# A change to a kernel

A Trainium2 kernel in Tile for eight cores. Each change is traced through the code before it is run; then its result is given, and at the end why.

## The inputs

From the reference program:

~~~python
kernel_name = 'mk_adaln_d1_jaxref_r4_a2eb44'
~~~

The reference program's inputs, by name, type and shape, before any split over the cores:

~~~text
L0_attn_x: bfloat16 [8, 1024, 256]
L0_attn_wq: bfloat16 [256, 256]
L0_attn_aq: bfloat16 [16, 256]
L0_attn_bq: bfloat16 [256, 16]
L0_attn_wk: bfloat16 [256, 256]
L0_attn_ak: bfloat16 [16, 256]
L0_attn_bk: bfloat16 [256, 16]
L0_attn_wv: bfloat16 [256, 256]
L0_attn_av: bfloat16 [16, 256]
L0_attn_bv: bfloat16 [256, 16]
L0_attn_wo: bfloat16 [256, 256]
L0_attn_ao: bfloat16 [16, 256]
L0_attn_bo: bfloat16 [256, 16]
L0_ffn_Wg: bfloat16 [4, 256]
L0_ffn_bg: bfloat16 [4]
L0_ffn_Wi: bfloat16 [1024, 256]
L0_ffn_Wo: bfloat16 [256, 1024]
L0_ffn_A: bfloat16 [4, 4, 256]
L0_ffn_B: bfloat16 [4, 1024, 4]
L0_c: bfloat16 [8, 256]
L0_wmod: bfloat16 [256, 1536]
~~~

## The kernel

This version passes the check below.

~~~python
import concourse.bass as bass
from concourse import mybir
BF = mybir.dt.bfloat16
F32 = mybir.dt.float32
ALU = mybir.AluOpType
AF = mybir.ActivationFunctionType
AX = mybir.AxisListType
PSUM = bass.MemoryType.PSUM
CW = 256
ORDER = (1, 0, 2, 3)
FIN = [(2, 3), (0, 1), (4, 5), (6,), (7,)]
SHIFT = 40.0
LAG = 2
def input_shard_spec():
    b = ("core_a", "core_b", "hbm")
    return {"L0_attn_x": (b, None, None), "L0_c": (b, None)}
def kernel(tc, ins, outs):
    nc = tc.nc
    out = outs[0]
    x = ins["L0_attn_x"]
    ctxs = []
    def pool(*a, **k):
        p = tc.tile_pool(*a, **k)
        ctxs.append(p)
        return p.__enter__()
    cst = pool(name="cst", bufs=1)
    big = pool(name="big", bufs=1)
    wk_ = pool(name="work", bufs=2)
    pp = pool(name="pp", bufs=20)
    ps_c = pool(name="ps_c", bufs=1, space=PSUM)
    ps_a = pool(name="ps_a", bufs=7, space=PSUM)
    pe_cols = [0]
    def width(o):
        n = 1
        for d in o.shape[1:]:
            n *= d
        return n
    def mm(o, **k):
        pe_cols[0] += width(o)
        return nc.tensor.matmul(o, **k)
    def tr(o, i, idn):
        pe_cols[0] += width(o)
        return nc.tensor.transpose(o, i, idn)
    xs = big.tile([128, 8, 256], BF, name="xs")
    def ldx(a, b):
        nc.sync.dma_start(out=xs[:, a:b, :], in_=x[:, a * 128:b * 128].rearrange("o (t p) d -> p (o t) d", p=128))
    c2 = cst.tile([2, 128], BF, name="c2")
    wmod = big.tile([128, 2, 1536], BF, name="wmod")
    wsrc = ins["L0_wmod"].rearrange("(k p) n -> p k n", p=128)
    wraw = {n: big.tile([128, 2, 256], BF, name="w" + n) for n in "qkvo"}
    Aall = cst.tile([128, 256], BF, name="Aall")
    Ball = cst.tile([128, 2, 4, 32], BF, name="Ball")
    warm = cst.tile([1, 8], F32, name="warm")
    ones = cst.tile([128, 512], BF, name="ones")
    ident = cst.tile([128, 128], BF, name="ident")
    zer = cst.tile([128, 240], BF, name="zer")
    nc.vector.memset(zer[:], 0.0)
    nc.vector.memset(Ball[:], 0.0)
    nc.vector.memset(warm[:], 0.0)
    nc.vector.memset(ones[:], 1.0)
    nc.vector.memset(Aall[:], 0.0)
    nc.gpsimd.affine_select(out=ident[:], in_=ones[:, 0:128], compare_op=ALU.is_equal, fill=0.0, base=0,
                            pattern=[[-1, 128]], channel_multiplier=1)
    def lda(n, eng):
        i = "qkvo".index(n)
        eng.dma_start(out=Aall[32 * i:32 * i + 16, :], in_=ins["L0_attn_a" + n][:, :])
    def ldb(n, eng):
        i = "qkvo".index(n)
        eng.dma_start(out=Ball[:, :, i, 0:16], in_=ins["L0_attn_b" + n].rearrange("(t p) r -> p t r", p=128))
    def ldw(n):
        nc.sync.dma_start(out=wraw[n][:], in_=ins["L0_attn_w" + n].rearrange("(t p) d -> p t d", p=128))
    ldx(2, 4)
    nc.sync.dma_start(out=c2[:], in_=ins["L0_c"].rearrange("o (k p) -> (o k) p", k=2))
    ldb("q", nc.scalar)
    ldb("k", nc.scalar)
    nc.scalar.activation(warm[:], warm[:], AF.Exp)
    ldb("v", nc.scalar)
    ldb("o", nc.scalar)
    nc.sync.dma_start(out=wmod[:, :, 0:512], in_=wsrc[:, :, 0:512])
    ldw("q")
    lda("q", nc.sync)
    ldw("k")
    lda("k", nc.sync)
    ldx(0, 2)
    ldw("v")
    lda("v", nc.sync)
    ldx(4, 8)
    lda("o", nc.sync)
    ldw("o")
    nc.sync.dma_start(out=wmod[:, :, 512:1536], in_=wsrc[:, :, 512:1536])
    WiS = big.tile([128, 8, 256], BF, name="WiS")
    nc.sync.dma_start(out=WiS[:], in_=ins["L0_ffn_Wi"].rearrange("(p j) d -> p j d", j=8))
    WoS = big.tile([128, 2, 1024], BF, name="WoS")
    nc.sync.dma_start(out=WoS[:], in_=ins["L0_ffn_Wo"].rearrange("(t p) f -> p t f", p=128))
    GA = cst.tile([128, 256], BF, name="GA")
    nc.gpsimd.memset(GA[:], 0.0)
    nc.sync.dma_start(out=GA[0:4, :], in_=ins["L0_ffn_Wg"][:, :])
    nc.sync.dma_start(out=GA[4:20, :], in_=ins["L0_ffn_A"].rearrange("e r d -> (e r) d"))
    Bf = cst.tile([128, 4, 8, 4], BF, name="Bf")
    nc.sync.dma_start(out=Bf[:], in_=ins["L0_ffn_B"].rearrange("e (p j) r -> p e j r", j=8))
    bgb = cst.tile([128, 4], BF, name="bgb")
    nc.sync.dma_start(out=bgb[:], in_=ins["L0_ffn_bg"][:].partition_broadcast(128))
    pj = cst.tile([128, 4], F32, name="pj")
    pmask = cst.tile([128, 2], F32, name="pmask")
    nc.gpsimd.memset(pj[:], 1.0)
    nc.gpsimd.affine_select(out=pj[:], in_=pj[:], pattern=[[-32, 4]], compare_op=ALU.is_ge, fill=0.0, base=0,
                            channel_multiplier=1)
    nc.gpsimd.affine_select(out=pj[:], in_=pj[:], pattern=[[32, 4]], compare_op=ALU.is_ge, fill=0.0, base=15,
                            channel_multiplier=-1)
    nc.vector.tensor_reduce(pmask[:, 0:1], pj[:], AX.X, ALU.add)
    nc.vector.tensor_scalar(pmask[:, 1:2], pmask[:, 0:1], -1.0, 1.0, ALU.mult, ALU.add)
    thr = cst.tile([128, 4, 4], F32, name="thr")
    nc.vector.memset(thr[:], 1.2e-38)
    for e in range(1, 4):
        nc.vector.memset(thr[:, e, 0:e], 0.0)
    mhalf = cst.tile([128, 2], F32, name="mhalf")
    nc.vector.memset(mhalf[:], -0.5)
    V = big.tile([128, 8, 16, 17], BF, name="V")
    lo_t = [cst.tile([128, len(f), 128], BF, name=f"lo{i}") for i, f in enumerate(FIN)]
    Bp2 = [cst.tile([128, 8, 128], BF, name=f"Bp2{i}") for i in range(2)]
    sT = cst.tile([128, 2, 2], BF, name="sT")
    def mk_silu():
        th = cst.tile([2, 128], F32, name="th")
        nc.scalar.activation(th[:], c2[:], AF.Tanh, scale=0.5)
        sl = cst.tile([2, 128], F32, name="sl")
        nc.vector.scalar_tensor_tensor(sl[:], th[:], 1.0, c2[:], ALU.add, ALU.mult)
        sl2 = cst.tile([2, 2, 128], BF, name="sl2")
        nc.vector.tensor_scalar(sl2[:, 0, :], sl[:], 0.5, None, ALU.mult)
        nc.vector.scalar_tensor_tensor(sl2[:, 1, :], sl[:], 0.5, sl2[:, 0, :], ALU.mult, ALU.subtract)
        sT_ps = ps_a.tile([128, 4], BF, name="sT_ps", tag="a")
        for hl in range(2):
            tr(sT_ps[:, 2 * hl:2 * hl + 2], sl2[:, hl, :], ident[0:2, 0:2])
        nc.vector.tensor_copy(sT[:], sT_ps[:].rearrange("p (a b) -> p a b", a=2))
    modc = cst.tile([128, 8], F32, name="modc")
    def mod_cols(first, col0):
        ps = ps_a.tile([128, 4], F32, name="modps", tag="a")
        for jj in range(2):
            for dt in range(2):
                for k in range(2):
                    for hl in range(2):
                        mm(ps[:, 2 * jj + dt:2 * jj + dt + 1],
                                         lhsT=wmod[:, k, (first + jj) * 256 + dt * 128:(first + jj) * 256 + dt * 128 + 128],
                                         rhs=sT[:, hl, k:k + 1], start=(k + hl == 0), stop=(k + hl == 2))
        nc.vector.tensor_copy(modc[:, col0:col0 + 2], ps[:, 0:2])
        nc.vector.tensor_scalar(modc[:, col0 + 2:col0 + 4], ps[:, 2:4], 1.0, None, ALU.add)
    hT = big.tile([128, 2, 1024], BF, name="hT")
    h2T = big.tile([128, 2, 1024], BF, name="h2T")
    x2 = big.tile([128, 8, 256], F32, name="x2")
    def ln_stats(src, ts):
        n = len(ts)
        mv = wk_.tile([128, 2, 2], F32, name="mv", bufs=4)
        for i, t in enumerate(ts):
            st = wk_.tile([128, 6], F32, name="st", bufs=4)
            nc.vector.bn_stats(st[:], src[:, t, :])
            nc.vector.bn_aggr(mv[:, i, :], st[:])
        ve = wk_.tile([128, 2], F32, name="ve", bufs=4)
        nc.gpsimd.tensor_scalar(ve[:, 0:n], mv[:, 0:n, 1], 1.0, 1e-5, ALU.mult, ALU.add)
        rs = wk_.tile([128, 2], F32, name="rs", bufs=4)
        nc.gpsimd.tensor_tensor(rs[:, 0:n], ve[:, 0:n], mhalf[:, 0:n], ALU.pow)
        return mv, rs
    def ln_norm(src, ts, mv, rs):
        xn = wk_.tile([128, 2, 256], BF, name="xn", bufs=4)
        for i, t in enumerate(ts):
            nc.vector.tensor_scalar(xn[:, i, :], src[:, t, :], mv[:, i, 0:1], rs[:, i:i + 1], ALU.subtract, ALU.mult)
        return xn
    def ln_tr(xn, ts, dst, mcol, act=False):
        n = len(ts)
        if act:
            pst = [ps_a.tile([128, 256], BF, name="lnps", tag="a") for _ in range(2)]
        else:
            ps = ps_a.tile([128, 2, 256], BF, name="lnps", tag="a")
            pst = [ps[:, dt] for dt in range(2)]
        for dt in range(2):
            for i in range(n):
                tr(pst[dt][:, i * 128:(i + 1) * 128], xn[:, i, dt * 128:(dt + 1) * 128], ident[:])
        for dt in range(2):
            sc, bi = modc[:, mcol + 2 + dt:mcol + 3 + dt], modc[:, mcol + dt:mcol + dt + 1]
            o = dst[:, dt, ts[0] * 128:(ts[-1] + 1) * 128]
            if act and dt == 1:
                nc.scalar.activation(o, pst[dt][:, 0:128 * n], AF.Identity, scale=sc, bias=bi)
            else:
                nc.vector.tensor_scalar(o, pst[dt][:, 0:128 * n], sc, bi, ALU.mult, ALU.add)
    Bt = cst.tile([128, 256], BF, name="Bt")
    WT = {}
    def mk_bt(lo, hi):
        bt_ps = ps_a.tile([128, 256], BF, name="bt_ps", tag="a")
        for ot in range(2):
            tr(bt_ps[lo:hi, ot * 128:(ot + 1) * 128],
                                Ball[:, ot, lo // 32:hi // 32].rearrange("p a b -> p (a b)"), ident[:])
        nc.scalar.mul(Bt[lo:hi], bt_ps[lo:hi], 1.0 / 16.0)
    def mkw(n):
        i = "qkvo".index(n)
        ps = ps_a.tile([128, 2, 256], F32, name="wps", tag="a")
        for dt in range(2):
            for ot in range(2):
                mm(ps[:, dt, ot * 128:(ot + 1) * 128], lhsT=wraw[n][:, ot, dt * 128:(dt + 1) * 128],
                                 rhs=ident[:], start=(dt + ot == 0), stop=False)
        for dt in range(2):
            mm(ps[:, dt, :], lhsT=Aall[32 * i:32 * i + 16, dt * 128:(dt + 1) * 128],
                             rhs=Bt[32 * i:32 * i + 16, :], start=False, stop=(dt == 1))
        WT[n] = big.tile([128, 2, 256], BF, name="WT" + n)
        return ps
    qT = big.tile([128, 2, 1024], BF, name="qT")
    kX = [big.tile([128, 2, 1024], BF, name=f"kX{i}") for i in range(2)]
    def proj(n, c, pro=False):
        sl_ = slice(c * CW, (c + 1) * CW)
        if n == "k" and pro:
            p = [ps_a.tile([128, 256], F32, name="kp", tag="a") for _ in range(2)]
            for mt in range(2):
                for k in range(2):
                    mm(p[mt][:], lhsT=WT[n][:, k, mt * 128:(mt + 1) * 128], rhs=hT[:, k, sl_], start=(k == 0), stop=(k == 1))
            for par in range(2):
                nc.vector.tensor_scalar(kX[par][:, 0, sl_], p[0][:], pmask[:, par:par + 1], None, ALU.mult)
                nc.scalar.activation(kX[par][:, 1, sl_], p[1][:], AF.Copy, scale=pmask[:, par:par + 1])
            return
        p = ps_a.tile([128, 2, 256], F32, name=n + "p", tag="a")
        for mt in range(2):
            for k in range(2):
                if n == "v":
                    mm(p[:, mt, :], lhsT=hT[:, k, c * CW + mt * 128:c * CW + (mt + 1) * 128],
                                     rhs=WT["v"][:, k, :], start=(k == 0), stop=(k == 1))
                else:
                    mm(p[:, mt, :], lhsT=WT[n][:, k, mt * 128:(mt + 1) * 128],
                                     rhs=hT[:, k, sl_], start=(k == 0), stop=(k == 1))
        if n == "q":
            if pro:
                nc.scalar.copy(qT[:, :, sl_], p[:])
            else:
                nc.vector.tensor_copy(qT[:, :, sl_], p[:])
        elif n == "k" and not pro:
            kf = wk_.tile([128, 2, 256], BF, name="kf")
            nc.vector.tensor_copy(kf[:], p[:])
            for par in range(2):
                nc.gpsimd.tensor_scalar(kX[par][:, :, sl_], kf[:], pmask[:, par:par + 1], None, ALU.mult)
        else:
            nc.vector.tensor_copy(V[:, 2 * c:2 * c + 2, :, 0:16], p[:].rearrange("p t (h d) -> p t h d", d=16))
    def g_proj(c):
        ts = (2 * c, 2 * c + 1)
        mv, rs = ln_stats(xs, ts)
        yield
        yield
        xn = ln_norm(xs, ts, mv, rs)
        yield
        ln_tr(xn, ts, hT, 0)
        yield
        proj("k", c)
        yield
        proj("q", c)
        yield
        proj("v", c)
        yield
    quads = []
    for c in ORDER:
        for t in (2 * c, 2 * c + 1):
            order = [t] + list(range(t))
            for n, kb in enumerate(order):
                quads.append((t, kb, n == 0, n == len(order) - 1))
    Sx, Px, cns, cxs = {}, {}, {}, [None]
    def q_scores(u):
        t, kb, first, last = quads[u]
        Sx[u] = [ps_a.tile([128, 2, 2, 128], F32, name="S", tag="a") for _ in range(4)]
        for mt in range(2):
            for par in range(2):
                for j in range(4):
                    r = slice(32 * j, 32 * j + 32)
                    nc.tensor.matmul(Sx[u][j][:, mt, par, :], lhsT=kX[par][r, mt, kb * 128:(kb + 1) * 128],
                                     rhs=qT[r, mt, t * 128:(t + 1) * 128], start=True, stop=True)
    def q_exp(u):
        t, kb, first, last = quads[u]
        S = Sx.pop(u)
        Px[u] = []
        for j in range(4):
            P = pp.tile([128, 4, 128], BF, name="P")
            Px[u].append(P)
            nc.scalar.activation(P[:], S[j][:].rearrange("p m r q -> p (m r) q"), AF.Exp, scale=0.25, bias=-SHIFT)
            if kb == t:
                nc.gpsimd.affine_select(out=P[:], in_=P[:], pattern=[[0, 4], [1, 128]],
                                        compare_op=ALU.is_ge, fill=0.0, base=0, channel_multiplier=-1)
    def q_pv(u):
        t, kb, first, last = quads[u]
        Ps = Px.pop(u)
        if first:
            cxs[0] = ps_c.tile([128, 512], F32, name="cx")
        cx = cxs[0][:, 0:272].rearrange("p (j m r e) -> p j m r e", j=4, m=2, r=2)
        for j in range(4):
            for m in range(2):
                for par in range(2):
                    i = 2 * m + par
                    nc.tensor.matmul(cx[:, j, m, par, :], lhsT=Ps[j][:, i, :], rhs=V[:, kb, 8 * m + 2 * j + par, :],
                                     start=(first and j + i == 0), stop=(last and j + i == 6), skip_group_check=True)
        if last:
            rc = wk_.tile([128, 4, 2, 2], F32, name="rc")
            nc.vector.reciprocal(rc[:], cx[:, :, :, :, 16])
            cn = cns[t] = wk_.tile([128, 2, 4, 2, 16], BF, name="cn", bufs=4)
            for m in range(2):
                nc.vector.tensor_tensor(cn[:, m], cx[:, :, m, :, 0:16],
                                        rc[:, :, m].unsqueeze(3).to_broadcast([128, 4, 2, 16]), ALU.mult)
            for i, f in enumerate(FIN):
                if f[-1] == t:
                    gens.append(g_finish(i))
    gsb = cst.tile([128, 2, 256], F32, name="gsb")
    WiT = big.tile([128, 2, 8, 128], BF, name="WiT")
    WoT = big.tile([128, 8, 256], BF, name="WoT")
    GAT = cst.tile([128, 2, 20], BF, name="GAT")
    BT = [big.tile([128, 8, 128], BF, name=f"BT{i}") for i in range(2)]
    flock = []
    half = [0]
    done = set()
    def g_prep():
        mod_cols(3, 4)
        srep = cst.tile([128, 2, 2, 128], BF, name="srep")
        nc.gpsimd.tensor_copy(srep[:], sT[:].unsqueeze(3).to_broadcast([128, 2, 2, 128]))
        yield
        yield
        graw = cst.tile([128, 512], F32, name="graw")
        for i, j in enumerate((2, 5)):
            gp = ps_a.tile([128, 256], F32, name="gp", tag="a")
            for k in range(2):
                for hl in range(2):
                    mm(gp[:], lhsT=srep[:, hl, k, :], rhs=wmod[:, k, j * 256:(j + 1) * 256],
                       start=(k + hl == 0), stop=(k + hl == 2))
            nc.vector.tensor_copy(graw[:, i * 256:(i + 1) * 256], gp[:])
            yield
        gm = cst.tile([128, 512], F32, name="gm")
        sg = cst.tile([128, 512], F32, name="sg")
        nc.vector.tensor_scalar(sg[:], graw[:], 0.0, 2.0, ALU.is_ge, ALU.mult)
        nc.vector.scalar_tensor_tensor(gm[:], graw[:], -1.0, graw[:], ALU.mult, ALU.max)
        nc.vector.tensor_scalar(gm[:], gm[:], 0.25, None, ALU.max)
        nc.vector.scalar_tensor_tensor(gsb[:].rearrange("p a b -> p (a b)"), sg[:], -1.0, gm[:], ALU.add, ALU.mult)
        yield
        ps = mkw("o")
        nc.vector.tensor_tensor(WT["o"][:], ps[:], gsb[:, 0:1, :].to_broadcast([128, 2, 256]), ALU.mult)
        done.add("out")
        yield
        for k in range(2):
            ps = ps_a.tile([128, 8, 128], BF, name="wips", tag="a")
            for j in range(8):
                tr(ps[:, j, :], WiS[:, j, k * 128:(k + 1) * 128], ident[:])
            nc.vector.tensor_copy(WiT[:, k], ps[:])
            yield
        ps = ps_a.tile([128, 2, 128], BF, name="gaps", tag="a")
        for k in range(2):
            tr(ps[:, k, :], GA[:, k * 128:(k + 1) * 128], ident[:])
        nc.vector.tensor_copy(GAT[:], ps[:, :, 0:20])
        Bs = Bf[:].rearrange("p e j r -> p j e r")
        v4 = lambda i, o0: Bp2[i][:, :, o0:o0 + 16].rearrange("p j (e r) -> p j e r", r=4)
        nc.gpsimd.tensor_copy(v4(0, 0), Bs)
        nc.gpsimd.tensor_copy(v4(1, 16), Bs)
        nc.gpsimd.tensor_scalar(v4(1, 0), Bs, -1.0, None, ALU.mult)
        yield
        for jh in range(2):
            ps = ps_a.tile([128, 4, 256], BF, name="wops", tag="a")
            for j in range(4):
                for t in range(2):
                    src = WoS[:, t, :].rearrange("p (q j) -> p j q", j=8)[:, jh * 4 + j, :]
                    tr(ps[:, j, t * 128:(t + 1) * 128], src, ident[:])
            nc.vector.tensor_tensor(WoT[:, jh * 4:(jh + 1) * 4, :], ps[:], gsb[:, 1:2, :].to_broadcast([128, 4, 256]), ALU.mult)
            yield
        for i in range(2):
            ps = ps_a.tile([128, 8, 128], BF, name="btps", tag="a")
            for j in range(8):
                tr(ps[:, j, :], Bp2[i][:, j, :], ident[:])
            nc.vector.tensor_copy(BT[i][:], ps[:])
            yield
        done.add("ffn")
    every = [big.tile([128, 8, 256 * len(f)], BF, name=f"ev{i}") for i, f in enumerate(FIN)]
    obs = [big.tile([128, len(f), 256], BF, name=f"ob{i}") for i, f in enumerate(FIN)]
    def dummy(n, w=512):
        d = ps_a.tile([128, 512], F32, name="warmup", tag="a")
        for _ in range(n):
            mm(d[:, 0:w], lhsT=ones[:, 0:128], rhs=ones[:, 0:w], start=True, stop=True)
    def g_finish(fi):
        ts = FIN[fi]
        n = len(ts)
        W = 128 * n
        tsl = slice(ts[0], ts[-1] + 1)
        hs = slice(ts[0] * 128, (ts[-1] + 1) * 128)
        tail = fi == len(FIN) - 1
        yield
        if not tail:
            yield
        while "out" not in done:
            yield
        cT = wk_.tile([128, 2, 256], BF, name="cT")
        ps2 = ps_a.tile([128, 2, 2, 128], BF, name="cps2", tag="a")
        for i, t in enumerate(ts):
            for k in range(2):
                tr(ps2[:, k, i, :], cns[t][:, k].rearrange("p j r d -> p (j r d)"), ident[:])
        nc.vector.tensor_copy(cT[:, :, 0:W], ps2[:, :, 0:n].rearrange("p k t q -> p k (t q)"))
        if tail:
            dummy(2)
        yield
        op = ps_a.tile([128, 2, 256], F32, name="op", tag="a")
        for i in range(n):
            for k in range(2):
                mm(op[:, i, :], lhsT=cT[:, k, i * 128:(i + 1) * 128], rhs=WT["o"][:, k, :],
                                 start=(k == 0), stop=(k == 1))
        nc.vector.tensor_tensor(x2[:, tsl, :], op[:, 0:n], xs[:, tsl, :], ALU.add)
        if tail:
            dummy(12)
        yield
        mv, rs = ln_stats(x2, ts)
        yield
        if not tail:
            yield
        xn = ln_norm(x2, ts, mv, rs)
        yield
        ln_tr(xn, ts, h2T, 4, act=tail)
        yield
        while "ffn" not in done:
            yield
        rp = ps_a.tile([128, 2, 20], F32, name="rp", tag="a")
        for i, t in enumerate(ts):
            for k in range(2):
                mm(rp[:, i, :], lhsT=h2T[:, k, t * 128:(t + 1) * 128], rhs=GAT[:, k, :],
                                 start=(k == 0), stop=(k == 1))
        nf = 512 // W
        def f_base(ps, b):
            for f in range(nf):
                for k in range(2):
                    mm(ps[:, f, :], lhsT=WiT[:, k, nf * b + f, :], rhs=h2T[:, k, hs],
                                     start=(f + k == 0), stop=False)
        def f_lora(ps, b, s):
            for f in range(nf):
                mm(ps[:, f, :], lhsT=BT[s][:, nf * b + f, :], rhs=lT[:, 0:W], start=False,
                                 stop=(f == nf - 1), skip_group_check=(s == 1))
        if tail:
            St = [ps_a.tile([128, nf, W], F32, name="Sf", tag="a") for _ in range(2)]
            for b in range(2):
                f_base(St[b], b)
            dummy(4)
        sh = [128, n, 4]
        R = wk_.tile([128, 2, 20], F32, name="R", bufs=3)
        L = wk_.tile([128, 2, 4], F32, name="L")
        nc.vector.tensor_tensor(L[:, 0:n], rp[:, 0:n, 0:4], bgb[:].unsqueeze(1).to_broadcast(sh), ALU.add)
        nc.vector.tensor_copy(R[:, 0:n, 4:20], rp[:, 0:n, 4:20])
        Ln = L[:, 0:n]
        D = wk_.tile([128, 2, 4, 4], F32, name="D")
        nc.vector.tensor_tensor(D[:, 0:n], Ln.unsqueeze(2).to_broadcast([128, n, 4, 4]),
                                Ln.unsqueeze(3).to_broadcast([128, n, 4, 4]), ALU.subtract)
        m1 = wk_.tile([128, 2], F32, name="m1")
        nc.vector.tensor_reduce(m1[:, 0:n], Ln, AX.X, ALU.max)
        nc.vector.tensor_tensor(D[:, 0:n], D[:, 0:n], thr[:].unsqueeze(1).to_broadcast([128, n, 4, 4]), ALU.is_ge)
        d = wk_.tile([128, 2, 4], F32, name="d")
        nc.vector.tensor_tensor(d[:, 0:n], Ln, m1[:, 0:n].unsqueeze(2).to_broadcast(sh), ALU.subtract)
        rank = wk_.tile([128, 2, 4], F32, name="rank")
        nc.vector.tensor_reduce(rank[:, 0:n], D[:, 0:n], AX.X, ALU.add)
        ex = wk_.tile([128, 2, 2, 4], F32, name="ex")
        if tail:
            nc.scalar.activation(ex[:, 0, 0:n], d[:, 0:n], AF.Exp)
        lo = lo_t[fi]
        rk4 = rank[:, 0:n].unsqueeze(3).to_broadcast([128, n, 4, 4])
        low = R[:, 0:n, 4:20].rearrange("p t (e r) -> p t e r", r=4)
        for s in range(2):
            nc.vector.scalar_tensor_tensor(lo[:, :, 16 * s:16 * s + 16].rearrange("p t (e r) -> p t e r", r=4), rk4, float(s),
                                           low, ALU.is_equal, ALU.mult)
        yield
        if not tail:
            yield
            nc.scalar.activation(ex[:, 0, 0:n], d[:, 0:n], AF.Exp)
        lps = ps_a.tile([128, 2, 128], BF, name="lps", tag="a")
        for i in range(n):
            tr(lps[:, i, :], lo[:, i, :], ident[:])
        lT = wk_.tile([128, 256], BF, name="lT")
        nc.vector.tensor_copy(lT[:, 0:W], lps[:, 0:n].rearrange("p t q -> p (t q)"))
        nc.vector.scalar_tensor_tensor(ex[:, 1, 0:n], rank[:, 0:n], 1.0, ex[:, 0, 0:n], ALU.is_equal, ALU.mult)
        zr = wk_.tile([128, 2, 2], F32, name="zr", bufs=3)
        nc.vector.tensor_reduce(zr[:, :, 0:n], ex[:, :, 0:n], AX.X, ALU.add)
        w = wk_.tile([128, 2, 2], F32, name="w", bufs=3)
        nc.vector.reciprocal(w[:, 0, 0:n], zr[:, 0, 0:n])
        if tail:
            nc.vector.tensor_tensor(w[:, 1, 0:n], w[:, 0, 0:n], zr[:, 1, 0:n], ALU.mult)
        else:
            rrep = wk_.tile([128, 2, 128], BF, name="rrep")
            for i in range(n):
                nc.vector.tensor_scalar(rrep[:, i, :], ones[:, 0:128], zr[:, 1, i:i + 1], None, ALU.mult)
            yield
            rb_ps = ps_a.tile([128, 256], F32, name="rb_ps", tag="a")
            for i in range(n):
                mm(rb_ps[:, i * 128:(i + 1) * 128], lhsT=rrep[:, i, :], rhs=ident[:], start=True, stop=True)
            rb = wk_.tile([128, 256], BF, name="rb")
            nc.vector.tensor_copy(rb[:, 0:W], rb_ps[:, 0:W])
            rbb = rb[:, 0:W].unsqueeze(1).to_broadcast([128, nf, W])
        rr = [wk_.tile([128, 8, W], BF, name=f"rr{s}{n}") for s in range(2)]
        if not tail:
            yield
            while flock:
                yield
            flock.append(fi)
            for b in range(8 // nf):
                while half[0]:
                    yield
                ps = ps_a.tile([128, nf, W], F32, name="fps", tag="a")
                js = slice(nf * b, nf * b + nf)
                f_base(ps, b)
                f_lora(ps, b, 0)
                nc.vector.tensor_scalar(rr[0][:, js, :], ps[:], 0.0, None, ALU.max)
                yield
                f_lora(ps, b, 1)
                nc.vector.scalar_tensor_tensor(rr[1][:, js, :], ps[:], 0.0, rbb, ALU.max, ALU.mult)
                nc.gpsimd.tensor_tensor(rr[0][:, js, :], rr[0][:, js, :], rr[1][:, js, :], ALU.add)
                yield
            yield
            po = ps_a.tile([128, 2, 256], F32, name="po", tag="a")
            for i in range(n):
                for jh in range(2):
                    for j in range(4 * jh, 4 * jh + 4):
                        mm(po[:, i, :], lhsT=rr[0][:, j, i * 128:(i + 1) * 128], rhs=WoT[:, j, :],
                                         start=(j == 0), stop=(j == 7))
                    yield
            for i in range(n):
                nc.vector.scalar_tensor_tensor(obs[fi][:, i, :], po[:, i, :], w[:, 0, i:i + 1], x2[:, ts[i], :], ALU.mult, ALU.add)
            flock.pop()
        else:
            for s in range(2):
                for b in range(2):
                    f_lora(St[b], b, s)
                    o = rr[s][:, nf * b:nf * b + nf, :]
                    if (s + b) % 2 == 0:
                        nc.scalar.activation(o, St[b][:], AF.Relu)
                    else:
                        nc.vector.tensor_scalar(o, St[b][:], 0.0, None, ALU.max)
            for i in range(n):
                pos = []
                for s in range(2):
                    po = ps_a.tile([128, 256], F32, name="po", tag="a")
                    pos.append(po)
                    for j in range(8):
                        mm(po[:], lhsT=rr[s][:, j, i * 128:(i + 1) * 128], rhs=WoT[:, j, :],
                                         start=(j == 0), stop=(j == 7))
                tm = wk_.tile([128, 256], F32, name="tm")
                nc.vector.scalar_tensor_tensor(tm[:], pos[0][:], w[:, 0, i:i + 1], x2[:, ts[i], :], ALU.mult, ALU.add)
                nc.vector.scalar_tensor_tensor(obs[fi][:, i, :], pos[1][:], w[:, 1, i:i + 1], tm[:], ALU.mult, ALU.add)
        cc.remote_dma_broadcast_einops(every[fi][:], obs[fi][:].rearrange("p t d -> p (t d)"), remote_sem=cc.sems[fi],
                                       repeat="R p f -> S p R f")
    E = mybir.EngineType
    with tc.collective(replica_groups=[list(range(8))], shared_outs=[e[:] for e in every], sems=len(FIN)) as cc:
        with tc.manual_schedule(engines={E.PE, E.Activation, E.DVE, E.Pool}):
            gens = []
            c0, c1 = ORDER[0], ORDER[1]
            t0, t1 = (2 * c0, 2 * c0 + 1), (2 * c1, 2 * c1 + 1)
            dummy(9)
            st0 = ln_stats(xs, t0)
            mk_silu()
            mk_bt(0, 64)
            xn0 = ln_norm(xs, t0, *st0)
            mod_cols(0, 0)
            dummy(2)
            psq = mkw("q")
            nc.scalar.copy(WT["q"][:], psq[:])
            st1 = ln_stats(xs, t1)
            psk = mkw("k")
            nc.vector.tensor_copy(WT["k"][:], psk[:])
            dummy(2)
            ln_tr(xn0, t0, hT, 0, act=True)
            mk_bt(64, 128)
            dummy(3)
            proj("q", c0, pro=True)
            proj("k", c0, pro=True)
            xn1 = ln_norm(xs, t1, *st1)
            psv = mkw("v")
            nc.vector.tensor_copy(WT["v"][:], psv[:])
            ln_tr(xn1, t1, hT, 0)
            dummy(2)
            q_scores(0)
            q_exp(0)
            proj("k", c1, pro=True)
            dummy(2)
            proj("v", c0)
            q_scores(1)
            q_exp(1)
            nc.gpsimd.memset(V[:, :, :, 16:17], 1.0)
            proj("v", c1)
            dummy(2)
            q_scores(2)
            for i in range(2):
                nc.gpsimd.memset(Bp2[i][:], 0.0)
            for i in range(len(FIN)):
                nc.gpsimd.memset(lo_t[i][:], 0.0)
            def phase():
                for e in list(gens):
                    try:
                        next(e)
                    except StopIteration:
                        gens.remove(e)
            def g_q(c):
                proj("q", c)
                yield
            pjg = {c: g_proj(c) for c in ORDER[2:]}
            pjg[c1] = g_q(c1)
            gens += [pjg[c1], pjg[ORDER[2]], g_prep()]
            PAD = 1900
            for u in range(2, len(quads) + LAG):
                pe_cols[0] = 0
                if u < len(quads):
                    q_exp(u)
                phase()
                if u + 1 < len(quads):
                    cn_ = quads[u + 1][0] // 2
                    if cn_ in pjg:
                        e = pjg.pop(cn_)
                        if e in gens:
                            for _ in e:
                                pass
                            gens.remove(e)
                        if cn_ == ORDER[2]:
                            gens.append(pjg[ORDER[3]])
                    q_scores(u + 1)
                q_pv(u - LAG)
                half[0] = 1
                phase()
                half[0] = 0
                while u < len(quads) and pe_cols[0] < PAD and not quads[u - LAG][3]:
                    mm(cxs[0][:, 272:512], lhsT=ones[:, 0:128], rhs=zer[:], start=False, stop=False, skip_group_check=True)
            while gens:
                phase()
        for i, f in enumerate(FIN):
            cc.wait_inc(cc.sems[i], 16, acquire=[every[i][:]])
            for k, t in enumerate(f):
                nc.sync.dma_start(out=out[:, t * 128:(t + 1) * 128, :].rearrange("r p d -> p r d"),
                                  in_=every[i][:, :, k * 256:(k + 1) * 256])
    for p in reversed(ctxs):
        p.__exit__(None, None, None)
~~~

## The check

Each version is built for the chip and then run in the instruction-level simulator with its race detector on. The run must end, and the outputs must be finite and agree with the reference within bounds. A version can fail by a data race, a semaphore race, a deadlock, NaN or inf, wrong values, a read of memory that it has not written, or a refusal by the build. The simulator fills memory that was never written with NaN and refuses most reads of bytes that still belong to an earlier tile. Tile gives a tile its slot at its first write; tiles of one tag take their slots in the order in which the code first writes them, while other ready work may be reordered; a deadlock over slots is found when the kernel is built. The race detector takes semaphore waits and drains, with what follows from them, as order. Queue order serves between TensorE's matmuls and transposes, except in the row-tile case below; on another engine it does not order a compute instruction's write after an earlier compute instruction's read, whatever the distance. It also counts as data races, when nothing orders them, two engines on one PSUM bank and 32-partition quadrant, reads included; two matmuls from different row tiles of one tiling mode into one bank and quadrant; and two Pool instructions in which different Q7 cores both read or both write the same 16 partitions, the cores being counted from each operand's start partition. A wait on an engine's compute instruction covers its earlier compute instructions. Most reads of SBUF or PSUM bytes last written under another tensor's name are refused, padding included.

## Change 1, to the kernel above

~~~diff
--- before.py
+++ after.py
@@ -7,9 +7,11 @@
 AX = mybir.AxisListType
 PSUM = bass.MemoryType.PSUM
 CW = 256
-ORDER = (1, 0, 2, 3)
-FIN = [(2, 3), (0, 1), (4, 5), (6,), (7,)]
-SHIFT = 40.0
+ORDER = (1, 2, 0, 3)
+FIN = [(2, 3), (4, 5), (0, 1), (6,), (7,)]
+SHIFT = 24.0
+HIGH = 100.0
+LOW = 46.0
 LAG = 2
 def input_shard_spec():
     b = ("core_a", "core_b", "hbm")
@@ -109,13 +111,35 @@
                             channel_multiplier=-1)
     nc.vector.tensor_reduce(pmask[:, 0:1], pj[:], AX.X, ALU.add)
     nc.vector.tensor_scalar(pmask[:, 1:2], pmask[:, 0:1], -1.0, 1.0, ALU.mult, ALU.add)
+    inj = cst.tile([128, 2], F32, name="inj")
+    ij = cst.tile([128, 2, 4], F32, name="ij")
+    nc.gpsimd.memset(ij[:], 1.0)
+    nc.gpsimd.affine_select(out=ij[:], in_=ij[:], pattern=[[16, 2], [-32, 4]], compare_op=ALU.is_equal, fill=0.0, base=-16,
+                            channel_multiplier=1)
+    nc.vector.tensor_reduce(inj[:], ij[:], AX.X, ALU.add)
+    injq = cst.tile([128, 2], F32, name="injq")
+    nc.vector.tensor_scalar(injq[:], inj[:], -4.0 * SHIFT, None, ALU.mult)
+    notinj = cst.tile([128, 2], F32, name="notinj")
+    nc.vector.tensor_scalar(notinj[:], inj[:], -1.0, 1.0, ALU.mult, ALU.add)
+    bo = cst.tile([128, 2, 16], BF, name="bo")
+    nc.gpsimd.memset(bo[:], 1.0)
+    nc.gpsimd.affine_select(out=bo[:], in_=bo[:], pattern=[[128, 2], [-16, 16]], compare_op=ALU.is_ge, fill=0.0, base=0,
+                            channel_multiplier=1)
+    nc.gpsimd.affine_select(out=bo[:], in_=bo[:], pattern=[[-128, 2], [16, 16]], compare_op=ALU.is_ge, fill=0.0, base=15,
+                            channel_multiplier=-1)
+    neg = cst.tile([128, 128], BF, name="neg")
+    nc.gpsimd.memset(neg[:], -1e30)
+    nc.gpsimd.affine_select(out=neg[:], in_=neg[:], pattern=[[1, 128]], compare_op=ALU.is_ge, fill=0.0, base=-1,
+                            channel_multiplier=-1)
+    mn = cst.tile([128, 2, 2, 128], BF, name="mn")
+    nc.gpsimd.memset(mn[:], 0.0)
     thr = cst.tile([128, 4, 4], F32, name="thr")
     nc.vector.memset(thr[:], 1.2e-38)
     for e in range(1, 4):
         nc.vector.memset(thr[:, e, 0:e], 0.0)
     mhalf = cst.tile([128, 2], F32, name="mhalf")
     nc.vector.memset(mhalf[:], -0.5)
-    V = big.tile([128, 8, 16, 17], BF, name="V")
+    Vc = [big.tile([128, 2, 16, 17], BF, name=f"V{c}") for c in range(4)]
     lo_t = [cst.tile([128, len(f), 128], BF, name=f"lo{i}") for i, f in enumerate(FIN)]
     Bp2 = [cst.tile([128, 8, 128], BF, name=f"Bp2{i}") for i in range(2)]
     sT = cst.tile([128, 2, 2], BF, name="sT")
@@ -200,40 +224,93 @@
                              rhs=Bt[32 * i:32 * i + 16, :], start=False, stop=(dt == 1))
         WT[n] = big.tile([128, 2, 256], BF, name="WT" + n)
         return ps
-    qT = big.tile([128, 2, 1024], BF, name="qT")
-    kX = [big.tile([128, 2, 1024], BF, name=f"kX{i}") for i in range(2)]
-    def proj(n, c, pro=False):
-        sl_ = slice(c * CW, (c + 1) * CW)
-        if n == "k" and pro:
-            p = [ps_a.tile([128, 256], F32, name="kp", tag="a") for _ in range(2)]
-            for mt in range(2):
-                for k in range(2):
-                    mm(p[mt][:], lhsT=WT[n][:, k, mt * 128:(mt + 1) * 128], rhs=hT[:, k, sl_], start=(k == 0), stop=(k == 1))
-            for par in range(2):
-                nc.vector.tensor_scalar(kX[par][:, 0, sl_], p[0][:], pmask[:, par:par + 1], None, ALU.mult)
-                nc.scalar.activation(kX[par][:, 1, sl_], p[1][:], AF.Copy, scale=pmask[:, par:par + 1])
-            return
+    kX01 = [big.tile([128, 2, 512], BF, name=f"kX01{i}") for i in range(2)]
+    kXc = {c: [big.tile([128, 2, 256], BF, name=f"kX{c}{i}") for i in range(2)] for c in (2, 3)}
+    qXc = [[big.tile([128, 2, 256], BF, name=f"qX{c}{i}") for i in range(2)] for c in range(4)]
+    def kx(par, kb):
+        if kb < 4:
+            return kX01[par][:, :, kb * 128:(kb + 1) * 128]
+        return kXc[kb // 2][par][:, :, (kb % 2) * 128:(kb % 2 + 1) * 128]
+    def qx(par, t):
+        return qXc[t // 2][par][:, :, (t % 2) * 128:(t % 2 + 1) * 128]
+    def proj_mm(p, n, mt, cols):
+        for k in range(2):
+            mm(p, lhsT=WT[n][:, k, mt * 128:(mt + 1) * 128], rhs=hT[:, k, cols], start=(k == 0), stop=(k == 1))
+    def proj_v(c, act=False):
+        p = ps_a.tile([128, 2, 256], F32, name="vp", tag="a")
+        for mt in range(2):
+            for k in range(2):
+                mm(p[:, mt, :], lhsT=hT[:, k, c * CW + mt * 128:c * CW + (mt + 1) * 128],
+                   rhs=WT["v"][:, k, :], start=(k == 0), stop=(k == 1))
+        o, i = Vc[c][:, :, :, 0:16], p[:].rearrange("p t (h d) -> p t h d", d=16)
+        if act:
+            nc.scalar.copy(o, i)
+        else:
+            nc.vector.tensor_copy(o, i)
+    def split(dst, src, ic):
+        for par in range(2):
+            nc.vector.tensor_scalar(dst[par][:], src[:], pmask[:, par:par + 1], ic[:, par:par + 1], ALU.mult, ALU.add)
+    def proj_f(n, c):
         p = ps_a.tile([128, 2, 256], F32, name=n + "p", tag="a")
         for mt in range(2):
-            for k in range(2):
-                if n == "v":
-                    mm(p[:, mt, :], lhsT=hT[:, k, c * CW + mt * 128:c * CW + (mt + 1) * 128],
-                                     rhs=WT["v"][:, k, :], start=(k == 0), stop=(k == 1))
-                else:
-                    mm(p[:, mt, :], lhsT=WT[n][:, k, mt * 128:(mt + 1) * 128],
-                                     rhs=hT[:, k, sl_], start=(k == 0), stop=(k == 1))
-        if n == "q":
-            if pro:
-                nc.scalar.copy(qT[:, :, sl_], p[:])
-            else:
-                nc.vector.tensor_copy(qT[:, :, sl_], p[:])
-        elif n == "k" and not pro:
-            kf = wk_.tile([128, 2, 256], BF, name="kf")
-            nc.vector.tensor_copy(kf[:], p[:])
-            for par in range(2):
-                nc.gpsimd.tensor_scalar(kX[par][:, :, sl_], kf[:], pmask[:, par:par + 1], None, ALU.mult)
-        else:
-            nc.vector.tensor_copy(V[:, 2 * c:2 * c + 2, :, 0:16], p[:].rearrange("p t (h d) -> p t h d", d=16))
+            proj_mm(p[:, mt, :], n, mt, slice(c * CW, (c + 1) * CW))
+        f = wk_.tile([128, 2, 256], BF, name=n + "f")
+        nc.vector.tensor_copy(f[:], p[:])
+        return f
+    def g_exact(t):
+        mx = wk_.tile([128, 4, 4], F32, name="mx")
+        for kb in [t] + list(range(t)):
+            for jp in (0, 2):
+                ps = [ps_a.tile([128, 4, 128], F32, name="Sn", tag="a") for _ in range(2)]
+                if kb == t:
+                    for p in ps:
+                        mm(p[:], lhsT=ident[:], rhs=neg[:].unsqueeze(1).to_broadcast([128, 4, 128]), start=True, stop=False,
+                           skip_group_check=True)
+                for mt in range(2):
+                    for par in range(2):
+                        for j in (jp, jp + 1):
+                            r = slice(32 * j, 32 * j + 32)
+                            nc.tensor.matmul(ps[j - jp][:, 2 * mt + par, :], lhsT=qx(par, t)[r, mt, :],
+                                             rhs=kx(par, kb)[r, mt, :], start=(kb != t), stop=True, skip_group_check=True)
+                for j in (jp, jp + 1):
+                    if kb == t:
+                        nc.vector.tensor_reduce(mx[:, j, :], ps[j - jp][:], AX.X, ALU.max)
+                    else:
+                        m2 = wk_.tile([128, 4], F32, name="m2")
+                        nc.vector.tensor_reduce(m2[:], ps[j - jp][:], AX.X, ALU.max)
+                        nc.vector.tensor_tensor(mx[:, j, :], mx[:, j, :], m2[:], ALU.max)
+                yield
+        for par in range(2):
+            o = mn[:, par].rearrange("p m (j r) -> p m j r", r=32)[:, :, :, 16 * (1 - par)]
+            nc.vector.tensor_scalar(o, mx[:].rearrange("p j (m r) -> p m j r", r=2)[:, :, :, par], 4.0 * SHIFT, -1.0,
+                                    ALU.add, ALU.mult)
+        yield
+        ps = ps_a.tile([128, 2, 2, 128], BF, name="mnT", tag="a")
+        for par in range(2):
+            for mt in range(2):
+                tr(ps[:, par, mt, :], mn[:, par, mt, :], ident[:])
+        for par in range(2):
+            nc.vector.scalar_tensor_tensor(qx(par, t), qx(par, t), notinj[:, par:par + 1], ps[:, par], ALU.mult, ALU.add)
+        yield
+    kmx = cst.tile([16, 1], F32, name="kmx")
+    kbs = cst.tile([16, 1], F32, name="kbs")
+    flg = {c: cst.tile([1, 1], mybir.dt.int32, name=f"flg{c}") for c in (1, 2, 3)}
+    def flag(c, qm):
+        kc = wk_.tile([16, 1], F32, name="kc")
+        nc.vector.scalar_tensor_tensor(kc[:], kmx[:], 1.0 / (16.0 * HIGH * HIGH), kbs[:], ALU.mult, ALU.max)
+        vi = wk_.tile([16, 1], BF, name="vi")
+        nc.vector.tensor_scalar(vi[:], qm, kc[:], 1.0, ALU.mult, ALU.is_ge)
+        return vi
+    def flag_mm(c, vi):
+        ps = ps_a.tile([1, 1], F32, name="vps", tag="a")
+        mm(ps[:], lhsT=vi[:], rhs=ones[0:16, 0:1], start=True, stop=True)
+        nc.vector.tensor_copy(flg[c][:], ps[:])
+    def guard(c):
+        rv = nc.values_load(flg[c][0:1, 0:1], min_val=0, max_val=16)
+        with tc.If(rv > 0):
+            for t in (2 * c, 2 * c + 1):
+                for _ in g_exact(t):
+                    pass
     def g_proj(c):
         ts = (2 * c, 2 * c + 1)
         mv, rs = ln_stats(xs, ts)
@@ -243,11 +320,31 @@
         yield
         ln_tr(xn, ts, hT, 0)
         yield
-        proj("k", c)
-        yield
-        proj("q", c)
-        yield
-        proj("v", c)
+        kf = proj_f("k", c)
+        sk = wk_.tile([128, 2, 256], BF, name="sk")
+        nc.gpsimd.tensor_tensor(sk[:], kf[:], kf[:], ALU.mult)
+        yield
+        split(kXc[c], kf, inj)
+        qf = proj_f("q", c)
+        sq = wk_.tile([128, 2, 256], BF, name="sq")
+        nc.gpsimd.tensor_tensor(sq[:], qf[:], qf[:], ALU.mult)
+        yield
+        split(qXc[c], qf, injq)
+        proj_v(c)
+        yield
+        yield
+        ps = ps_a.tile([16, 2, 256], F32, name="nps", tag="a")
+        for i, f in enumerate((sk, sq)):
+            for mt in range(2):
+                mm(ps[:, i, :], lhsT=bo[:, mt, :], rhs=f[:, mt, :], start=(mt == 0), stop=(mt == 1))
+        nm = wk_.tile([16, 2], F32, name="nm")
+        nc.vector.tensor_reduce(nm[:], ps[:], AX.X, ALU.max)
+        nc.vector.tensor_tensor(kmx[:], kmx[:], nm[:, 0:1], ALU.max)
+        vi = flag(c, nm[:, 1:2])
+        yield
+        yield
+        flag_mm(c, vi)
+        yield
         yield
     quads = []
     for c in ORDER:
@@ -259,12 +356,13 @@
     def q_scores(u):
         t, kb, first, last = quads[u]
         Sx[u] = [ps_a.tile([128, 2, 2, 128], F32, name="S", tag="a") for _ in range(4)]
-        for mt in range(2):
-            for par in range(2):
-                for j in range(4):
-                    r = slice(32 * j, 32 * j + 32)
-                    nc.tensor.matmul(Sx[u][j][:, mt, par, :], lhsT=kX[par][r, mt, kb * 128:(kb + 1) * 128],
-                                     rhs=qT[r, mt, t * 128:(t + 1) * 128], start=True, stop=True)
+        for jp in (0, 2):
+            for mt in range(2):
+                for par in range(2):
+                    for j in (jp, jp + 1):
+                        r = slice(32 * j, 32 * j + 32)
+                        nc.tensor.matmul(Sx[u][j][:, mt, par, :], lhsT=kx(par, kb)[r, mt, :],
+                                         rhs=qx(par, t)[r, mt, :], start=True, stop=True)
     def q_exp(u):
         t, kb, first, last = quads[u]
         S = Sx.pop(u)
@@ -272,7 +370,7 @@
         for j in range(4):
             P = pp.tile([128, 4, 128], BF, name="P")
             Px[u].append(P)
-            nc.scalar.activation(P[:], S[j][:].rearrange("p m r q -> p (m r) q"), AF.Exp, scale=0.25, bias=-SHIFT)
+            nc.scalar.activation(P[:], S[j][:].rearrange("p m r q -> p (m r) q"), AF.Exp, scale=0.25)
             if kb == t:
                 nc.gpsimd.affine_select(out=P[:], in_=P[:], pattern=[[0, 4], [1, 128]],
                                         compare_op=ALU.is_ge, fill=0.0, base=0, channel_multiplier=-1)
@@ -286,7 +384,7 @@
             for m in range(2):
                 for par in range(2):
                     i = 2 * m + par
-                    nc.tensor.matmul(cx[:, j, m, par, :], lhsT=Ps[j][:, i, :], rhs=V[:, kb, 8 * m + 2 * j + par, :],
+                    nc.tensor.matmul(cx[:, j, m, par, :], lhsT=Ps[j][:, i, :], rhs=Vc[kb // 2][:, kb % 2, 8 * m + 2 * j + par, :],
                                      start=(first and j + i == 0), stop=(last and j + i == 6), skip_group_check=True)
         if last:
             rc = wk_.tile([128, 4, 2, 2], F32, name="rc")
@@ -537,8 +635,7 @@
     with tc.collective(replica_groups=[list(range(8))], shared_outs=[e[:] for e in every], sems=len(FIN)) as cc:
         with tc.manual_schedule(engines={E.PE, E.Activation, E.DVE, E.Pool}):
             gens = []
-            c0, c1 = ORDER[0], ORDER[1]
-            t0, t1 = (2 * c0, 2 * c0 + 1), (2 * c1, 2 * c1 + 1)
+            t0, t1 = (2, 3), (0, 1)
             dummy(9)
             st0 = ln_stats(xs, t0)
             mk_silu()
@@ -552,25 +649,81 @@
             psk = mkw("k")
             nc.vector.tensor_copy(WT["k"][:], psk[:])
             dummy(2)
-            ln_tr(xn0, t0, hT, 0, act=True)
+            xn1 = ln_norm(xs, t1, *st1)
+            pst = [ps_a.tile([128, 512], BF, name="lnps", tag="a") for _ in range(2)]
+            for ts, xn in ((t0, xn0), (t1, xn1)):
+                for dt in range(2):
+                    for i, t in enumerate(ts):
+                        tr(pst[dt][:, t * 128:(t + 1) * 128], xn[:, i, dt * 128:(dt + 1) * 128], ident[:])
+            nc.vector.tensor_scalar(hT[:, 0, 0:512], pst[0][:], modc[:, 2:3], modc[:, 0:1], ALU.mult, ALU.add)
+            nc.scalar.activation(hT[:, 1, 0:512], pst[1][:], AF.Identity, scale=modc[:, 3:4], bias=modc[:, 1:2])
             mk_bt(64, 128)
-            dummy(3)
-            proj("q", c0, pro=True)
-            proj("k", c0, pro=True)
-            xn1 = ln_norm(xs, t1, *st1)
+            hs_ps = ps_a.tile([128, 2], F32, name="hs_ps", tag="a")
+            for dt in range(2):
+                for i in range(2):
+                    mm(hs_ps[:, dt:dt + 1], lhsT=xn1[:, i, dt * 128:(dt + 1) * 128], rhs=ones[:, 0:1], start=(i == 0), stop=(i == 1))
+            dummy(2)
+            kp = [ps_a.tile([128, 512], F32, name="kp", tag="a") for _ in range(2)]
+            for mt in range(2):
+                proj_mm(kp[mt][:], "k", mt, slice(0, 512))
+            qp = [ps_a.tile([128, 256], F32, name="qp", tag="a") for _ in range(2)]
+            for mt in range(2):
+                proj_mm(qp[mt][:], "q", mt, slice(256, 512))
+            sk0 = cst.tile([128, 2, 512], BF, name="sk0")
+            sq0 = cst.tile([128, 2, 256], BF, name="sq0")
+            hb = cst.tile([128, 2], F32, name="hb")
+            nc.vector.scalar_tensor_tensor(hb[:], hs_ps[:], 1.0 / 256.0, modc[:, 2:4], ALU.mult, ALU.mult)
+            hbb = cst.tile([128, 2], BF, name="hbb")
+            nc.vector.tensor_tensor(hbb[:], hb[:], modc[:, 0:2], ALU.add)
+            for d, s_ in ((sk0, kp), (sq0, qp)):
+                for mt in (1, 0):
+                    nc.scalar.activation(d[:, mt, :], s_[mt][:], AF.Square)
+            kb_ps = ps_a.tile([128, 2], F32, name="kb_ps", tag="a")
+            for mt in range(2):
+                for k in range(2):
+                    mm(kb_ps[:, mt:mt + 1], lhsT=WT["k"][:, k, mt * 128:(mt + 1) * 128], rhs=hbb[:, k:k + 1],
+                       start=(k == 0), stop=(k == 1))
+            skb = cst.tile([128, 2], BF, name="skb")
+            nc.scalar.activation(skb[:], kb_ps[:], AF.Square)
+            nps = ps_a.tile([16, 512], F32, name="nps", tag="a")
+            for mt in range(2):
+                mm(nps[:], lhsT=bo[:, mt, :], rhs=sk0[:, mt, :], start=(mt == 0), stop=(mt == 1))
+            npq = ps_a.tile([16, 257], F32, name="npq", tag="a")
+            for mt in range(2):
+                mm(npq[:, 0:256], lhsT=bo[:, mt, :], rhs=sq0[:, mt, :], start=(mt == 0), stop=(mt == 1))
+            for mt in range(2):
+                mm(npq[:, 256:257], lhsT=bo[:, mt, :], rhs=skb[:, mt:mt + 1], start=(mt == 0), stop=(mt == 1))
+            for par in range(2):
+                nc.scalar.activation(kX01[par][:, 1, :], kp[1][:], AF.Identity, scale=pmask[:, par:par + 1],
+                                     bias=inj[:, par:par + 1])
+            nc.vector.tensor_reduce(kmx[:], nps[:], AX.X, ALU.max)
+            qm = cst.tile([16, 1], F32, name="qm")
+            nc.vector.tensor_reduce(qm[:], npq[:, 0:256], AX.X, ALU.max)
+            nc.vector.tensor_scalar(kbs[:], npq[:, 256:257], 1.0 / (16.0 * LOW * LOW), None, ALU.mult)
+            vi = flag(1, qm[:])
+            for par in range(2):
+                nc.vector.tensor_scalar(kX01[par][:, 0, :], kp[0][:], pmask[:, par:par + 1], inj[:, par:par + 1],
+                                        ALU.mult, ALU.add)
+                nc.scalar.activation(qXc[1][par][:, 1, :], qp[1][:], AF.Identity, scale=pmask[:, par:par + 1],
+                                     bias=injq[:, par:par + 1])
+                if par == 0:
+                    flag_mm(1, vi)
+            for par in range(2):
+                nc.vector.tensor_scalar(qXc[1][par][:, 0, :], qp[0][:], pmask[:, par:par + 1], injq[:, par:par + 1],
+                                        ALU.mult, ALU.add)
             psv = mkw("v")
-            nc.vector.tensor_copy(WT["v"][:], psv[:])
-            ln_tr(xn1, t1, hT, 0)
+            nc.scalar.copy(WT["v"][:], psv[:])
             dummy(2)
+            guard(1)
             q_scores(0)
             q_exp(0)
-            proj("k", c1, pro=True)
+            proj_v(1)
             dummy(2)
-            proj("v", c0)
             q_scores(1)
             q_exp(1)
-            nc.gpsimd.memset(V[:, :, :, 16:17], 1.0)
-            proj("v", c1)
+            proj_v(0)
+            for c in range(4):
+                nc.gpsimd.memset(Vc[c][:, :, :, 16:17], 1.0)
             dummy(2)
             q_scores(2)
             for i in range(2):
@@ -583,28 +736,33 @@
                         next(e)
                     except StopIteration:
                         gens.remove(e)
-            def g_q(c):
-                proj("q", c)
+            def g_zero():
+                qf = proj_f("q", 0)
                 yield
-            pjg = {c: g_proj(c) for c in ORDER[2:]}
-            pjg[c1] = g_q(c1)
-            gens += [pjg[c1], pjg[ORDER[2]], g_prep()]
+                yield
+                split(qXc[0], qf, injq)
+                for t in (0, 1):
+                    yield from g_exact(t)
+            pjg = {2: g_proj(2), 0: g_zero(), 3: g_proj(3)}
+            gens += [pjg[2], g_prep()]
+            first_q = {c: min(i for i, q in enumerate(quads) if q[0] // 2 == c) for c in ORDER}
             PAD = 1900
             for u in range(2, len(quads) + LAG):
                 pe_cols[0] = 0
                 if u < len(quads):
                     q_exp(u)
                 phase()
+                for c in ORDER[1:]:
+                    if u + 2 == first_q[c]:
+                        for _ in pjg[c]:
+                            pass
+                        if pjg[c] in gens:
+                            gens.remove(pjg[c])
+                        if c == 2:
+                            gens += [pjg[0], pjg[3]]
+                    if u + 1 == first_q[c] and c != 0:
+                        guard(c)
                 if u + 1 < len(quads):
-                    cn_ = quads[u + 1][0] // 2
-                    if cn_ in pjg:
-                        e = pjg.pop(cn_)
-                        if e in gens:
-                            for _ in e:
-                                pass
-                            gens.remove(e)
-                        if cn_ == ORDER[2]:
-                            gens.append(pjg[ORDER[3]])
                     q_scores(u + 1)
                 q_pv(u - LAG)
                 half[0] = 1
~~~

### Trace

1. The diff in its order, without judgement.
 - Constants: `ORDER = (1, 2, 0, 3)`, `FIN` reordered, `SHIFT` 24, new `HIGH` and `LOW`.
 - New constant tiles `inj`, `ij`, `injq`, `notinj`, `bo`, `neg`, `mn`; `V` becomes four tiles `Vc[c]`.
 - `qT`, `kX` and `proj` become `kX01`, `kXc`, `qXc`, `kx`, `qx`, `proj_mm`, `proj_v`, `split`, `proj_f`.
 - `g_exact` is new: PSUM tag `a` pairs `Sn`, work tiles `mx` and `m2`, and a transpose `mnT`.
 - `flag`, `flag_mm` and `guard` are new, with `values_load` and `tc.If`.
 - `g_proj` gains squares, norms and a flag. `q_scores` goes by pairs of `j`. `q_exp` loses its bias.
 - The prologue is rebuilt for 512 columns. The main loop exhausts `pjg[c]` two trips early and calls `guard`; chunk 0 runs `g_zero`.

2. Injected rows. In `ij` the select value is -16 + p + 16a - 32b, so ones stand at p = 16 + 32b for a = 0 and p = 32b for a = 1. `pmask[:, 0]` covers rows 32j to 32j+15 and `pmask[:, 1]` the others, so each injected row is masked out of its parity. The product of `injq` and `inj` is -96, and scale 0.25 makes it -24, which replaces the old bias.

3. Does `neg` mask the right triangle? It keeps -1e30 where i - p - 1 >= 0. In `g_exact` lhsT is `qx`, so the output partition is the query and the free index the key: keys after the query are masked. The broadcast rhs has 512 columns, one bank, and the later matmuls use start=False when `kb == t`. It closes.

4. Row tiles. With `jp` = 0, `ps[0]` takes only rows of j = 0 and `ps[1]` only j = 1. The second pair gets new tiles, whose slot reuse waits on the DVE reductions. The ident matmul uses 128 rows, another tiling mode, and queue order serves. `q_scores` still gives each j its own tile. No bank conflict among row tiles is seen.

5. Other PSUM groups. `npq` has 257 fp32 columns, 1028 bytes. Its group on column 256 begins after columns 0:256 are complete, so its bit clear harms nothing. `hs_ps` and `kb_ps` finish each column before opening the next. DVE and ACT both read `kp[0]`, but the tile framework serialises two engines on one bank. Each new vector operation has at most one PSUM tensor input.

6. Loop trips. Quads per tile: t = 2, 3 give 3 + 4, t = 4, 5 give 5 + 6, t = 0, 1 give 1 + 2. So `first_q` is 0 for chunk 1, 7 for chunk 2, 18 for chunk 0, 21 for chunk 3. Chunk 2's generator ends at u = 5 and guard(2) comes at u = 6 before `q_scores(7)`. Chunk 0 ends by u = 16, chunk 3 by u = 19. For queries in chunk 2, `kx` reaches `kX01` (keys 0 to 3) and `kXc[2]`, all written by then. Each `Vc[c]` is written with its ones before the first `q_pv` that reads it.

7. Slots around guard(2): `g_zero` joins `gens` at u = 5. It makes `qf` in the second phase, passes one yield at u = 6, and first enters `g_exact` after guard(2). So `mx` is not held across that If. `Sn` needs two of seven banks, and its reads are written before each yield. No slot cycle is visible. The `cn` tag has four slots; by t = 0 (`q_pv` at u = 20) the finish of (2, 3), queued at u = 8, has long been able to read its pair.

8. Space, bytes per partition. `cst`: 21600 old + 4832 new = 26432. `big`: thirteen groups of 4096 (53248), `wmod` 6144, `Vc` 4352, `x2` and `qXc` 16384, `every` 32768, total 112896. `pp`: 20480. `work`: 48416, including `kf`, `qf`, `sk`, `sq` at 2048 each and `rr` at 24576. The total is 208224. The Trainium skill's SBUF page leaves about 208 KiB, 212992, so it fits by about 4.7 KiB.

9. Now the write of the row maxima in `g_exact`:
 `o = mn[:, par].rearrange("p m (j r) -> p m j r", r=32)[:, :, :, 16 * (1 - par)]`
 `mn[:, par]` is [128, 2, 128], so `o` is [128, m = 2, j = 4].
 The input is `mx[:].rearrange("p j (m r) -> p j m r", r=2)[:, :, :, par]`. `mx` is [128, 4, 4], filled as `mx[:, j, :]` with inner index 2m + par, so the input is [128, j = 4, m = 2].
 Output and input are [128, 2, 4] against [128, 4, 2]. The element counts agree at 8; the shapes do not.

10. Is this traced for certain? `guard(1)` traces `g_exact(2)` inside `tc.If` whatever the flag holds, and `g_zero` runs it unconditionally for t = 0 and 1. So the instruction is both built and executed. A shape check on an elementwise operand refuses it at the first `guard(1)`. The surrounding code reshapes even contiguous operands to equal shapes, for example `sT_ps[:].rearrange("p (a b) -> p a b", a=2)` and `gsb[:].rearrange("p a b -> p (a b)")`, which fits such a check but does not prove it.

11. If only counts are compared, what follows? Flat element 1 of `o` is (m 0, j 1) and of the input (j 0, m 1): the maxima go to other heads. The row added is then minus another head's maximum. A shift constant over the keys cancels in `cx` over its column 16, provided no exponent overflows and no denominator vanishes. For ordinary scores the result still agrees with the reference. So a count-only builder would probably let the kernel pass.

12. Flags: `flg` is written from PSUM by `flag_mm` before `guard` loads it, and the sum of 16 values of 0 or 1 lies within 0 to 16. `kmx` and `kbs` are written before `flag(1, ...)`. Nothing unwritten is read.

13. Ranking: races, slots, space and unwritten bytes all closed. The one defect on the page is the transposed operand of step 9, met while the kernel is built. Whether the builder compares shapes or counts is not printed; the forecast leans to a refusal by the build, with a pass through the shift's cancellation as the main alternative.

Verdict before the run: the build refuses it (chance of passing: 40 in 100).

### Result

The version deadlocked.

~~~text
concourse.bass_interp.DeadlockException: Deadlock detected!
Tile Sn_2563 (needed by I-2561, BassTileConditionalBlock from kernel.py::310) is waiting for a slot of tag 'a' of pool 'ps_a' (bufs=7); only 1 of that tag's slots is held (by po_2530), but this control-flow block can't start until as many are free as its body uses.
If the tiles on a line above must be live at the same time, raise bufs= for their tag or give some of them another tag.
Core 0, ins I-3058, InstMatmult from kernel.py::364 deadlocked waiting for instruction I-2790, InstTensorScalarPtr from kernel.py::293 to complete in instruction I-3058
Core 0, ins I-3058, InstMatmult from kernel.py::364 deadlocked waiting for instruction I-2561, BassTileConditionalBlock from kernel.py::310 to start in instruction I-3058
Core 0, ins I-3058, InstMatmult from kernel.py::364 deadlocked waiting for instruction I-3048, InstMatmult from kernel.py::45 to start in instruction I-3058
Core 0, ins I-3059, InstMatmult from kernel.py::364 deadlocked waiting for instruction I-2790, InstTensorScalarPtr from kernel.py::293 to complete in instruction I-3059
Core 0, ins I-3059, InstMatmult from kernel.py::364 deadlocked waiting for instruction I-3058, InstMatmult from kernel.py::364 to start in instruction I-3059
Core 0, ins I-3060, InstMatmult from kernel.py::364 deadlocked waiting for instruction I-3059, InstMatmult from kernel.py::364 to start in instruction I-3060
Core 0, ins I-3060, InstMatmult from kernel.py::364 deadlocked waiting for instruction I-3048, InstMatmult from kernel.py::45 to start in instruction I-3060
Core 0, ins I-3061, InstMatmult from kernel.py::364 deadlocked waiting for instructi
~~~

## Trying a fix

The message has tile `Sn_2563` of the conditional block I-2561 waiting on tag `a` of `ps_a` (bufs=7); one slot is held, by `po_2530`. The body of `guard` opens more than seven `Sn` tiles, so it likely wants all seven slots. Step 7 followed only guard(2). guard(3) comes at u = 20: `g_finish(0)`, queued at u = 8, has written `po` and yielded, and its reads are traced only in phases after the `If`. The block waits for the slot of `po`, and the last use of `po` stands behind the block. The loop's `guard(c)` line set this off. A repair must trace the last reads of every open `fps` and `po` before the block. `flock` marks exactly that span, and the full eight banks leave no room for a separate tag. The message is cut at its end.

~~~diff
--- before.py
+++ after.py
@@ -762,4 +762,6 @@
                             gens += [pjg[0], pjg[3]]
                     if u + 1 == first_q[c] and c != 0:
+                        while flock:
+                            phase()
                         guard(c)
                 if u + 1 < len(quads):
~~~

At most four extra phases end `g_finish(0)`, so its `po` reads precede the block. `g_finish(1)`, queued at u = 19, has taken two steps and cannot reach `flock` in four more; the other generators read their banks before yielding. No tile is added, so the space stays as it was. The remaining risk is a race or a value fault that the deadlock hid, such as the flag load or the conditional writes of `qXc`; it is moderate. Chance of passing: 77 in 100.

The patched version passed the check.

The run confirms that ending the open finish before `guard(c)` removes the deadlock; it was no run on a chip. It shows nothing of the block's exact need. The patch cures the fault and gives up the overlap of that finish with later trips. "A repair must trace the last reads" is false: a body that wrote all its rounds into the same two `Sn` tiles and one `mnT` tile would use three slots, and six were free. Calling `tile()` before `tc.If` would not do this by itself, since a tile takes its slot at its first write. "No room for a separate tag" is false too, since `bufs=7` could be split.

## Why change 1 failed

The rule that decides comes from the message: a control-flow block starts only when as many slots of a tag are free as its body uses, because an If is scheduled as one unit. Before the change the loop had no `tc.If`. A tile open across a `yield` then only took one slot away from the ring, and each new tile waited for one slot at a time while the generators went on to their reads.

On a chip. The build stops while the instructions are being ordered, so no program exists and nothing reaches a chip.

The trace in hindsight. Step 7 failed: "`Sn` needs two of seven banks" and "No slot cycle is visible". It treated the If body as code that releases slots as it goes, and it looked only at guard(2). The printed loops give 28 + 1 and 32 + 1 allocations of tag `a` in the body at guard(3), 62 in all. The phase count that step 6 began, carried on to u = 20, finds `po` half accumulated; in the patched version three more phases end it.

Step 9 reads the input as [128, j = 4, m = 2]. The printed pattern maps `p j (m r)` to `p m j r`, so the input is [128, m = 2, j = 4], the shape of `o`, and each maximum goes to its own head. The refusal forecast in step 10 and the permuted maxima of step 11 rest on that misreading, and the patched version passes with the line untouched. Step 13's "races, slots, space and unwritten bytes all closed" is wrong about slots, and its "one defect on the page" is no defect.

To carry over. When a conditional block that allocates from a shared tag is put between generator steps, count the slots its whole body needs and list every tile of that tag still held at that trip, for each place the block is called.
